# A change to a kernel

A Trainium2 kernel in Tile. Each change is traced through the code before it is run; then its result is given, and at the end why.

## The inputs

The reference program's inputs, by name, type and shape:

~~~text
x: float32 [16, 1024, 256]
adj: int32 [16, 1024, 1024]
L0_gnn_W: float32 [4, 256, 64]
L0_gnn_a_src: float32 [4, 5, 64]
L0_gnn_a_dst: float32 [4, 5, 64]
L0_gnn_bias: float32 [4, 64]
L0_gnn_ln_gamma: float32 [4, 64]
L0_gnn_ln_beta: float32 [4, 64]
L1_gnn_gamma1: float32 [256]
L1_gnn_beta1: float32 [256]
L1_gnn_gamma2: float32 [256]
L1_gnn_beta2: float32 [256]
L1_gnn_W1: float32 [256, 1024]
L1_gnn_b1: float32 [1024]
L1_gnn_W2: float32 [1024, 256]
L1_gnn_b2: float32 [256]
~~~

## The kernel

This version passes the check below. Parts that the changes do not touch are left out, as marked.

~~~python
import math
from contextlib import ExitStack
import concourse.bass as bass
import concourse.tile as tile
from concourse import mybir
from concourse._compat import with_exitstack
from concourse.masks import make_identity
F32 = mybir.dt.float32
BF16 = mybir.dt.bfloat16
I32 = mybir.dt.int32
U8 = mybir.dt.uint8
AF = mybir.ActivationFunctionType
OP = mybir.AluOpType
PSUM = bass.MemoryType.PSUM
P = 128
NEG0 = -1e9
NEG1 = -1e30
EPS_HEAD = 1e-6
# ... lines 19 to 24 stand in the diff
    tc: tile.TileContext,
    x: bass.AP,
    adj: bass.AP,
    w0: bass.AP,
    a_src: bass.AP,
    a_dst: bass.AP,
    bias0: bass.AP,
    lng0: bass.AP,
    lnb0: bass.AP,
    gamma1: bass.AP,
    beta1: bass.AP,
    gamma2: bass.AP,
    beta2: bass.AP,
    w1: bass.AP,
    b1: bass.AP,
    w2: bass.AP,
    b2: bass.AP,
# ... lines 42 to 48 stand in the diff
    DFF = w1.shape[1]
    H1 = 8
    HD = D // H1
    NB = N // P
    DC = D // P
    FC = DFF // P
    HALF = 512
    NH = N // HALF
    BPH = HALF // P
    Q = 32
    TILE = 64
    PAIR = 2
    GB = 2
    QUAD = 4
    NEAR0 = math.sqrt(0.5 - 2.0**-10)
    NEAR1 = math.sqrt(0.5 + 2.0**-10)
# ... lines 65 to 83 stand in the diff
    nc.vector.memset(spread, 0.0)
    for h in range(H0):
        nc.vector.memset(spread[h * Q : h * Q + 1, :], 1.0)
    unit = const.tile([P, Q], F32, name="unit")
    nc.vector.memset(unit, 0.0)
# ... lines 89 to 101 left out
    apart = [const.tile([P, H0, Q], F32, name=f"apart{g}") for g in range(GB)]
    for t in apart:
        nc.vector.memset(t, 0.0)
    terms = ((a_src, nc.sync, w0e[:, :, D + H0 : D + 2 * H0]), (a_dst, nc.scalar, w0e[:, :, D : D + H0]))
    at = one.tile([P, 3, PAIR, HO, T], F32, name="v0")
    vectors = [at[:, i, :, :, :] for i in range(3)] + [one.tile([P, PAIR, HO, T], F32, name="xl")]
    for i, (src, queue, _) in enumerate(terms):
        for pair in range(H0 // PAIR):
            queue.dma_start(
                vectors[i * PAIR + pair].rearrange("p h e t -> p (h e t)"),
                bass.AP(
# ... lines 113 to 117 left out
    def rows(queue, src, name):
        t = const.tile([P, D], F32, name=name)
        queue.dma_start(t, bass.AP(tensor=src.tensor, offset=src.offset, ap=[[0, P], [1, D]]))
        return t
    bias0_r = rows(nc.scalar, bias0, "bias0_r")
    for i, (_, _, dst) in enumerate(terms):
        for c in range(DC):
            t = two.tile([P, H0, HO], F32, name="z")
            for pair in range(H0 // PAIR):
                heads = slice(pair * PAIR, (pair + 1) * PAIR)
                nc.vector.tensor_mul(
                    t[:, heads, :],
# ... lines 130 to 132 left out
            nc.vector.tensor_reduce(dst[:, c, :], t, axis=mybir.AxisListType.X, op=OP.add)
    lng0_r, lnb0_r, b2_r = [
        const.tile([P, D], F32, name=name) for name in ("lng0_r", "lnb0_r", "b2_r")
    ]
    g1_c, be1_c, g2_c, be2_c = [const.tile([P, DC], F32, name=name) for name in ("g1_c", "be1_c", "g2_c", "be2_c")]
# ... lines 138 to 153 stand in the diff
                nc.tensor.matmul(
                    pb[:, f : f + 1],
                    w1_sb[:, c, f * P : (f + 1) * P],
                    be2_c[:, c : c + 1],
# ... lines 158 to 164 stand in the diff
    def power(src, n, name):
        r = small.tile([P, n], F32, name=name)
        nc.gpsimd.tensor_tensor(r, src, mhalf[:, :n], op=OP.pow)
        return r
    def statistics(src, mv):
        st = small.tile([P, 6], F32, name="st")
        nc.vector.bn_stats(st, src)
        nc.vector.bn_aggr(mv, st)
    def minus_mean(mean, r, n):
        t = small.tile([P, n], F32, name=f"t{n}")
        nc.vector.scalar_tensor_tensor(t, mean, -1.0, r, op0=OP.mult, op1=OP.mult)
        return t
    def scale_shift(dst, src, t, r, n):
        for g in range(n):
            nc.scalar.activation(dst[:, g, :], src[:, g, :], AF.Identity, bias=t[:, g : g + 1], scale=r[:, g : g + 1])
    banks0 = [{"busy": False, "readers": [], "taken": i} for i in range(2)]
    def bank0(shape, dtype=F32):
        i = min((i for i in range(2) if not banks0[i]["busy"]), key=lambda i: banks0[i]["taken"])
# ... lines 183 to 189 stand in the diff
        return ps_s.tile(shape, F32, name="ps")
    def transpose_rows(dst, src, scale=None, shift=None):
        pt = side_bank([P, DC, GB, P])
        for g in range(GB):
            for c in range(DC):
                nc.tensor.transpose(pt[:, c, g, :], src[:, g, c * P : (c + 1) * P], ident)
        pt = pt.rearrange("p c g q -> p c (g q)")
        if scale is None:
            nc.scalar.copy(dst, pt)
        else:
            for c in range(DC):
# ... lines 201 to 224 stand in the diff
        nc.sync.dma_start(t, x[b, k * P : (k + count) * P, :].rearrange("(g p) d -> p g d", p=P))
    adj_blocks = {}
    x_blocks = {}
    def load_adj(i):
        b, k = divmod(i, NB)
        if b < B:
            ak = adj_blocks[i] = three.tile([P, N], BF16, name="ak")
            nc.gpsimd.dma_start(ak, adj[b, k * P : (k + 1) * P, :])
    def load_blocks(i):
        b, k = divmod(i, NB // GB)
        if b < B:
            xk = x_blocks[i] = two.tile([P, GB, D], F32, name="xk")
            load_x(xk, b, k * GB, GB)
    def prepare(b, hb, esr, v0, dinv, mask):
        def turn_mask(k):
            i = b * NB + k
            ak = adj_blocks.pop(i)
            pt, _ = bank0([P, NB, P], BF16)
            for j in range(NB):
                nc.tensor.transpose(pt[:, j, :], ak[:, j * P : (j + 1) * P], identb)
            nc.scalar.activation(
                mask[k // BPH][:, :, k % BPH * P : (k % BPH + 1) * P],
                pt,
                AF.Square,
                bias=shift_c,
                scale=-(NEAR0 + NEAR1),
                accum_out=types[:, i : i + 1],
            )
            load_adj(i + 3)
        for k in range(0, NB, GB):
            i = b * (NB // GB) + k // GB
            load_blocks(i + 1)
# ... lines 257 to 265 stand in the diff
            for g in range(GB):
                ph, bank = bank0([P, D + 2 * H0])
                for c in range(DC):
                    nc.tensor.matmul(ph, xT[:, c, g * P : (g + 1) * P], w0e[:, c, :], start=c == 0, stop=c == DC - 1)
                nc.scalar.copy(apart[g][:, :, 0], ph[:, D + H0 : D + 2 * H0])
# ... lines 271 to 284 stand in the diff
        for g in range(GB):
            nc.tensor.transpose(es[:, g, :], apart[g].rearrange("p h q -> p (h q)"), ident)
        nc.scalar.copy(dst, es.rearrange("p g q -> p (g q)"))
        yield from ()
    def values0(v, ph):
        t = two.tile([P, H0, HO], F32, name="z")
        nc.vector.tensor_add(t.rearrange("p h e -> p (h e)"), ph[:, 0:D], bias0_r)
        nc.vector.tensor_mul(v[:, :, 0:HO], t, v[:, :, HO : HO + 1].to_broadcast([P, H0, HO]))
        yield from ()
    def attention0(b, hb, v0, esr, dinv, factors, mask, rinv):
        groups = [(n, pair) for n in range(NH) for pair in range(H0 // PAIR)]
        steps = [(n, hd, j4) for n in range(NH) for hd in range(H0) for j4 in range(0, NB, 4)]
        def spread_factor(n, pair):
            cb = two.tile([P, PAIR, HALF], F32, name="cb")
            pbs = [ps_s.tile([P, HALF], F32, name="ps") for _ in range(PAIR)]
            for e in range(PAIR):
                q = slice((pair * PAIR + e) * Q, (pair * PAIR + e + 1) * Q)
                nc.tensor.matmul(pbs[e], spread[q, :], esr[q, n * HALF : (n + 1) * HALF], start=True, stop=True)
            for e in range(PAIR):
                nc.scalar.activation(cb[:, e, :], pbs[e], AF.Exp, scale=0.99)
            return cb
        def weights(n, hd, j4):
            ps = []
            cb = cbs[n, hd // PAIR]
            for j2 in (j4, j4 + 2):
                p = four.tile([P, 2, HALF], F32, name="p0")
# ... lines 311 to 319 left out
                ps.append(p)
            return ps
        def products(ps, hd, j4, av):
            for i in range(4):
                for q in range(BPH):
                    for at in range(0, P, TILE):
                        nc.tensor.matmul(
                            av[at : at + TILE, q, :],
                            ps[i // 2][:, i % 2, q * P + at : q * P + at + TILE],
                            v0[:, j4 + i, hd, :],
                            start=j4 + i == 0 and q == 0,
# ... lines 331 to 340 stand in the diff
                bank["busy"] = True
            products(ps, hd, j4, av)
            if i + 1 < len(steps):
                ps = weights(*steps[i + 1])
            if j4 == 0 and i + 3 < len(steps) and hd % PAIR == PAIR - 1:
                g = steps[i + 3][0], steps[i + 3][1] // PAIR
                cbs[g] = spread_factor(*g)
            if j4 == NB - 4:
                t = two.tile([P, BPH, HO], F32, name="relu")
                relu = divide0(av, t, rinv[:, n * BPH : (n + 1) * BPH, hd])
# ... lines 351 to 362 stand in the diff
        complete(relu)
        h = o[:, :, hd * HO : (hd + 1) * HO]
        nc.vector.tensor_add(h, h, t)
        if hd % PAIR < PAIR - 1:
            return
        for first in range(hd):
            complete(norms[b, n, first])
        rowwise = [P, BPH, D]
        heads = slice((hd - PAIR + 1) * HO, (hd + 1) * HO)
        oh = o[:, :, heads].rearrange("p g (h e) -> p g h e", e=HO)
        per_head = [P, BPH, PAIR, HO]
        s = small.tile([P, BPH, PAIR], F32, name="s0")
        nc.vector.tensor_reduce(s, oh, axis=mybir.AxisListType.X, op=OP.add)
# ... lines 376 to 388 stand in the diff
        )
        nc.vector.tensor_scalar(v, v, 1.0 / HO, EPS_HEAD, op0=OP.mult, op1=OP.add)
        r = power(v.rearrange("p g e -> p (g e)"), BPH * PAIR, "r0").rearrange("p (g e) -> p g e", e=PAIR)
        pair = o[:, :, heads]
# ... lines 393 to 404 stand in the diff
        v2 = small.tile([P, 2, BPH], F32, name="v2")
# ... lines 406 to 427 stand in the diff
            pt = side_bank([P, GB, DC, P])
            for i in range(GB):
                for c in range(DC):
                    nc.tensor.transpose(pt[:, i, c, :], nT[:, c, (g + i) * P : (g + i + 1) * P], ident)
# ... lines 432 to 438 stand in the diff
        def exponentials(n, quad, jb):
            keys = slice(jb % BPH * P, (jb % BPH + 1) * P)
            of_keys, of_queries = half(jb // BPH)[2], half(n)[2]
            tiles = [ps_s.tile([P, HALF], F32, name="ps") for _ in range(QUAD)]
            for e in range(QUAD):
                q = slice(e * HD, (e + 1) * HD)
                nc.tensor.matmul(tiles[e], of_keys[q, quad, keys], of_queries[q, quad, :], start=True, stop=True)
            ps = []
            for e in range(0, QUAD, PAIR):
                p = six.tile([P, PAIR, HALF], F32, name="p")
                for i in range(PAIR):
                    nc.scalar.activation(p[:, i, :], tiles[e + i], AF.Exp, scale=SCALE1)
                ps.append(p)
            return ps
        def masked(n, quad, jb, ps):
            for p in ps:
                nc.vector.tensor_mul(p, p, mask[n][:, jb, None, :].to_broadcast([P, PAIR, HALF]))
        def products(quad, jb, ps, moved, held):
            values = half(jb // BPH)[1][:, jb % BPH, :, :]
            for e in range(PAIR):
                hd = quad * QUAD + e
                for at, v in ((e, values[:, hd, 0:HD]), (PAIR + e, unit)):
                    nc.tensor.matmul(
                        moved[at * Q : (at + 1) * Q, :], v, ps[0][:, e, :], start=jb == 0, stop=jb == NB - 1
                    )
            for e in range(PAIR):
                hd = quad * QUAD + PAIR + e
                for q in range(BPH):
                    for at in range(0, P, Q):
                        nc.tensor.matmul(
                            held[at : at + Q, q, e, :],
                            ps[1][:, e, q * P + at : q * P + at + Q],
                            values[:, hd, :],
                            start=jb == 0 and e == 0 and q == 0,
                            stop=jb == NB - 1 and e == PAIR - 1 and q == BPH - 1,
# ... lines 474 to 486 stand in the diff
                moved = ps_o.tile([P, HALF], F32, name="po")
                held = ps_o.tile([P, BPH, PAIR, HD + 1], F32, name="po")
            products(quad, jb, ready.pop(i - LAG), moved, held)
            if jb == NB - 1:
# ... lines 491 to 500 stand in the diff
        of_heads = o.rearrange("p k (h e) -> p k h e", e=HD)
        rinv = rinv[:, n * BPH : (n + 1) * BPH, :]
        def divide(first, sums, src):
            heads = slice(quad * QUAD + first, quad * QUAD + first + PAIR)
            nc.vector.reciprocal(rinv[:, :, heads], sums)
# ... lines 506 to 520 stand in the diff
        rowwise = [P, BPH, D]
        nc.vector.tensor_add(o, o, x1)
        mv = small.tile([P, BPH, 2], F32, name="mv1")
        for g in range(BPH):
            statistics(o[:, g, :], mv[:, g, :])
        v = small.tile([P, BPH], F32, name="v1s")
# ... lines 527 to 539 stand in the diff
        yield from ()
    def in_range(values):
        for op, bound in ((OP.max, LOW), (OP.min, HIGH)):
            seen = small.tile([P, NR], F32, name="seen")
            nc.vector.scalar_tensor_tensor(seen, values, bound, values, op0=op, op1=OP.is_equal)
            nc.vector.tensor_tensor(okr, okr, seen, op=OP.min)
    def mlp(b, halves):
        chunks = [(n, q) for n in range(NH) for q in range(0, BPH, GB)]
        def first(yT, q, f, hid):
            ph = ps_s.tile([P, GB * P], F32, name="ps")
            for c in range(DC):
                nc.tensor.matmul(
                    ph,
                    w1_sb[:, c, f * P : (f + 1) * P],
                    yT[:, c, q * P : (q + GB) * P],
# ... lines 555 to 557 left out
            nc.scalar.activation(hid[f // 4][:, f % 4, :], ph, AF.Gelu, bias=b1_sb[:, f : f + 1], scale=1.0)
        def second(n, q, g, hid, x1):
            k = n * BPH + q + g
            complete(halves[n][3])
            po = ps_o.tile([P, D], F32, name="po")
            for f in range(FC):
                nc.tensor.matmul(
                    po,
                    hid[f // 4][:, f % 4, g * P : (g + 1) * P],
                    w2_sb[:, f, :],
                    start=f == 0,
# ... lines 569 to 576 stand in the diff
            x1, yT = halves[n][:2]
            hid = []
            for f in range(FC):
                if f % 4 == 0:
# ... lines 581 to 594 stand in the diff
        mv = small.tile([P, 2], F32, name="mv")
        statistics(z[:, 0, :], mv)
# ... lines 597 to 605 stand in the diff
    norms = {}
    def finish_norms(b, n):
        for chain in [c for at, c in norms.items() if at[:2] == (b, n)]:
            complete(chain)
    place = [[0, 0.0], [0, 0.0]]
    def layer0():
        for b in range(B):
            place[0][:] = b, 0.0
            seen = three.tile([P, NR], F32, name="ranges")
            rinv1 = seen[:, 0 : NB * H1].rearrange("p (k h) -> p k h", h=H1)
            rinv0 = seen[:, NB * H1 : NB * (H1 + H0)].rearrange("p (k h) -> p k h", h=H0)
            factors = seen[:, NB * (H1 + H0) : NR].rearrange("p (k h) -> p k h", h=H0)
            hb = []
            esr = one.tile([P, N], F32, name="esr")
            dinv = two.tile([P, NB, H0], F32, name="dinv")
            v0 = one.tile([P, NB, H0, HO + 1], F32, name="v0")
            mask = [two.tile([P, NB, HALF], U8, name=f"mask{n}") for n in range(NH)]
            yield from prepare(b, hb, esr, v0, dinv, mask)
            handed[b] = seen, rinv1, mask
            yield from attention0(b, hb, v0, esr, dinv, factors, mask, rinv0)
        place[0][:] = B, 0.0
    def layer1():
        for b in range(B):
            place[1][:] = b, 0.0
            seen, rinv1, mask = handed.pop(b)
            def half(n):
                finish_norms(b, n)
                return handed[b, n]
            yT = [two.tile([P, DC, HALF], F32, name="yT") for _ in range(NH)]
            halves = {}
            def done(n, o, heads):
                x1 = handed[b, n][0]
# ... lines 638 to 645 stand in the diff
            in_range(seen)
# ... lines 647 to 652 stand in the diff
        for (start, low), (end, high) in zip(COURSE, COURSE[1:]):
            if done < end:
                return b + low + (high - low) * (done - start) / (end - start)
        return b + COURSE[-1][1]
    for i in range(3):
# ... lines 658 to 674 stand in the diff
    nc.vector.tensor_scalar(right, types, N / 2 + 2.0, None, op0=OP.is_lt)
    nc.vector.tensor_reduce(ok, right, axis=mybir.AxisListType.X, op=OP.min)
    least = const.tile([P, 1], F32, name="least_r")
    nc.vector.tensor_reduce(least, okr, axis=mybir.AxisListType.X, op=OP.min)
    nc.vector.tensor_tensor(ok, ok, least, op=OP.min)
@with_exitstack
def general_path(
    ctx: ExitStack,
    tc: tile.TileContext,
    x: bass.AP,
    adj: bass.AP,
    w0: bass.AP,
    a_src: bass.AP,
    a_dst: bass.AP,
    bias0: bass.AP,
    lng0: bass.AP,
    lnb0: bass.AP,
    gamma1: bass.AP,
    beta1: bass.AP,
    gamma2: bass.AP,
    beta2: bass.AP,
    w1: bass.AP,
    b1: bass.AP,
    w2: bass.AP,
    b2: bass.AP,
    out: bass.AP,
):
    nc = tc.nc
    B, N, D = x.shape
    H0, _, HO = w0.shape
    T = a_src.shape[2]
    DFF = w1.shape[1]
    H1 = 8
    HD = D // H1
    NB = N // P
    DC = D // P
    FC = DFF // P
    HALF = 512
    NH = N // HALF
# ... lines 714 to 718 left out
    const = ctx.enter_context(tc.tile_pool(name="const", bufs=1))
    one = ctx.enter_context(tc.tile_pool(name="one", bufs=1))
    two = ctx.enter_context(tc.tile_pool(name="two", bufs=2))
    three = ctx.enter_context(tc.tile_pool(name="three", bufs=3))
    small = ctx.enter_context(tc.tile_pool(name="small", bufs=4))
    ps_s = ctx.enter_context(tc.tile_pool(name="ps_s", bufs=2, space=PSUM))
    ps_t = ctx.enter_context(tc.tile_pool(name="ps_t", bufs=2, space=PSUM))
    ps_o = ctx.enter_context(tc.tile_pool(name="ps_o", bufs=2, space=PSUM))
    ident = const.tile([P, P], F32, name="ident")
    make_identity(nc, ident)
    sel = const.tile([3 * G, R], BF16, name="sel")
    nc.vector.memset(sel, 0.0)
    for g in range(3):
        nc.vector.tensor_copy(sel[g * G : g * G + R, :], ident[g * G : g * G + R, g * G : g * G + R])
# ... lines 733 to 739 left out
    for name, src in (("asrc", a_src), ("adst", a_dst)):
# ... lines 741 to 747 left out
        avec.append(a)
    def rows(src, name):
        t = const.tile([P, D], F32, name=name)
        nc.scalar.dma_start(t, bass.AP(tensor=src.tensor, offset=src.offset, ap=[[0, P], [1, D]]))
# ... lines 752 to 766 left out
    def rstd(var, eps, n):
        v = small.tile([P, n], F32, name=f"v{n}")
        nc.vector.tensor_scalar(v, var, eps, None, op0=OP.add)
        r = small.tile([P, n], F32, name=f"r{n}")
        nc.gpsimd.tensor_tensor(r, v, mhalf[:, :n], op=OP.pow)
        return r
    def normalise(dst, src):
        st = small.tile([P, 6], F32, name="st")
        nc.vector.bn_stats(st, src)
        mv = small.tile([P, 2], F32, name="mv")
# ... lines 777 to 779 left out
    def norm_affine(dst, src, g, b):
        t = two.tile([P, D], F32, name="na")
# ... lines 782 to 784 left out
    def transpose_rows(dst, src, k):
        pt = ps_t.tile([P, BPH, P], F32, name="pt")
        for c in range(DC):
            nc.tensor.transpose(pt[:, c, :], src[:, k, c * P : (c + 1) * P], ident)
        nc.scalar.copy(dst[:, :, k * P : (k + 1) * P], pt[:, :DC, :])
    def prepare(xb):
        xT = two.tile([P, DC, N], F32, name="fT")
        for k in range(NB):
            transpose_rows(xT, xb, k)
        h = one.tile([P, NB, D], F32, name="h")
        for k in range(NB):
            ph = ps_o.tile([P, D], F32, name="po")
            for c in range(DC):
                nc.tensor.matmul(ph, xT[:, c, k * P : (k + 1) * P], w0f[:, c, :], start=c == 0, stop=c == DC - 1)
            nc.vector.tensor_copy(h[:, k, :], ph)
        hT = one.tile([P, DC, N], F32, name="big")
        for m in range(DC):
            ph = ps_s.tile([P, N], F32, name="ps")
            for n in range(NH):
                cols = slice(n * HALF, (n + 1) * HALF)
                for c in range(DC):
                    nc.tensor.matmul(
                        ph[:, cols], w0f[:, c, m * P : (m + 1) * P], xT[:, c, cols], start=c == 0, stop=c == DC - 1
                    )
            nc.scalar.copy(hT[:, m, :], ph)
        parts = []
        for name, a in zip(("es3", "ed3"), avec):
            pe = ps_s.tile([P, N], F32, name="ps")
# ... lines 813 to 816 left out
            e3 = two.tile([3 * G, N], BF16, name=name)
            rest = one.tile([3 * G, N], F32, name="rest")
# ... lines 819 to 826 left out
            parts.append(e3)
        return h, parts[0], parts[1]
    def masks(b, k, neg1):
        ak = two.tile([P, N], I32, name="ak")
        nc.sync.dma_start(ak, adj[b, k * P : (k + 1) * P, :])
        mt = two.tile([P, T, N], U8, name="mt")
        for t in range(T):
            nc.gpsimd.tensor_scalar(mt[:, t, :], ak, float(t + 1), None, op0=OP.is_equal)
        neg0 = two.tile([P, N], F32, name="neg0")
# ... lines 836 to 838 left out
    def logits0(k, hd, es3, ed3, mt, neg0, sums):
        w = two.tile([P, N], F32, name="w")
        for t in range(T):
            yield
            r = hd * T + t
            e = ps_s.tile([P, N], F32, name="ps")
# ... lines 845 to 860 left out
        p = three.tile([P, N], F32, name="p")
        nc.vector.scalar_tensor_tensor(p, w, 0.01, w, op0=OP.mult, op1=OP.max)
        mx = small.tile([P, 1], F32, name="mx")
        nc.vector.tensor_tensor_reduce(p, p, neg0, 1.0, -3e38, OP.add, OP.max, mx)
        nmx = small.tile([P, 1], F32, name="nmx")
        nc.vector.tensor_scalar(nmx, mx, -1.0, None, op0=OP.mult)
        nc.scalar.activation(p, p, AF.Exp, bias=nmx, scale=1.0, accum_out=sums[:, hd : hd + 1])
        return p
    def after0(k, av, sums, xb, h, x1, nrm):
        rinv = small.tile([P, H0], F32, name="rinv0")
        nc.vector.reciprocal(rinv, sums)
        o = two.tile([P, H0, HO], F32, name="o")
        nc.vector.tensor_mul(o, av, rinv[:, :, None].to_broadcast([P, H0, HO]))
# ... lines 874 to 876 left out
        mv = small.tile([P, H0, 2], F32, name="mv0")
        for hd in range(H0):
            st = small.tile([P, 6], F32, name="st")
# ... lines 880 to 887 left out
        normalise(x1[:, k, :], of)
        norm_affine(nrm[:, k, :], x1[:, k, :], g1_r, be1_r)
    def logits1(k, hd, nT, neg1, sums, mxs):
        c, q = divmod(hd * HD, P)
        s = ps_s.tile([P, N], F32, name="ps")
        for n in range(NH):
            cols = slice(n * HALF, (n + 1) * HALF)
            nc.tensor.matmul(
                s[:, cols], nT[q : q + HD, c, k * P : (k + 1) * P], nT[q : q + HD, c, cols], start=True, stop=True
            )
        p = three.tile([P, N], F32, name="p")
        mx = mxs[:, hd : hd + 1]
        nc.vector.tensor_tensor_reduce(p, s, neg1[:, k, :], SCALE1, -3e38, OP.add, OP.max, mx)
        nmx = small.tile([P, 1], F32, name="nmx")
        nc.vector.tensor_scalar(nmx, mx, -1.0, None, op0=OP.mult)
        nc.scalar.activation(p, p, AF.Exp, bias=nmx, scale=1.0, accum_out=sums[:, hd : hd + 1])
        return p
    def after1(k, av, sums, mxs, x1, xs, yT):
        edge = small.tile([P, H1], F32, name="edge")
        nc.vector.tensor_scalar(edge, mxs, NEG1 / 10, None, op0=OP.is_gt)
        rinv = small.tile([P, H1], F32, name="rinv1")
        nc.vector.reciprocal(rinv, edge)
        nc.vector.tensor_mul(edge, edge, rinv)
        nc.vector.reciprocal(rinv, sums)
        nc.vector.tensor_mul(rinv, rinv, edge)
        o = two.tile([P, H1, HD], F32, name="o")
# ... lines 914 to 920 left out
        pt = ps_t.tile([P, BPH, P], F32, name="pt")
# ... lines 922 to 924 left out
    def mlp(b, yT, xs):
        for n in range(NH):
            cols = slice(n * HALF, (n + 1) * HALF)
            hid = one.tile([P, FC, HALF], F32, name="big")
            for f in range(FC):
                ph = ps_s.tile([P, HALF], F32, name="ps")
# ... lines 931 to 935 left out
            for q in range(BPH):
                k = n * BPH + q
                po = ps_o.tile([P, D], F32, name="po")
# ... lines 939 to 946 left out
    def attention(nheads, width, front, values, after):
        todo = [(k, hd) for k in range(NB) for hd in range(nheads)]
        acc, weights, turned = {}, {}, {}
        def products(k, hd):
            if hd == 0:
                acc[k] = ps_o.tile([P, nheads, width], F32, name="po")
# ... lines 953 to 965 left out
        def turn(k, hd):
            p = weights.pop((k, hd))
            pT = turned[k, hd] = three.tile([P, NB, P], F32, name="pT")
            for g in range(NH):
                pt = ps_t.tile([P, BPH, P], F32, name="pt")
# ... lines 971 to 978 left out
        for i in range(len(todo) + len(stages) - 1):
            running = [f(*todo[i - s]) for s, f in enumerate(stages) if 0 <= i - s < len(todo)]
            while running:
                running = [r for r in running if next(r, running) is not running]
    with tc.For_i(0, B) as b:
# ... lines 984 to 987 left out
        x1 = one.tile([P, NB, D], F32, name="x1")
        nrm = one.tile([P, NB, D], F32, name="nrm")
        nT = two.tile([P, DC, N], F32, name="fT")
# ... lines 991 to 996 left out
        def done0(k, av):
# ... lines 998 to 1001 left out
        yT = two.tile([P, DC, N], F32, name="fT")
# ... lines 1003 to 1013 left out
def tile_two_graph_layers(ctx: ExitStack, tc: tile.TileContext, *args: bass.AP):
# ... lines 1015 to 1019 left out
    with tc.tile_pool(name="ps_v", bufs=1, space=PSUM) as ps_v, tc.tile_pool(name="sb_v", bufs=1) as sb_v:
        ident = sb_v.tile([P, P], F32, name="ident_v")
# ... lines 1022 to 1037 left out
def kernel(**inputs):
# ... lines 1039 to 1048 left out
    arrays, args = {}, []
    for name in _INS:
        a = _np.ascontiguousarray(laid[name])
        arrays[f"in_{name}_dram"] = a
        args.append(nc.dram_tensor(f"in_{name}_dram", a.shape, _mybir.dt.from_np(a.dtype), kind="ExternalInput").ap())
    shape = tuple(laid["x"].shape)
    args.append(nc.dram_tensor("out_0_dram", shape, F32, kind="ExternalOutput").ap())
# ... lines 1056 to 1059 left out
~~~

## The check

Each version is built for the chip and then run in the instruction-level simulator with its race detector on. The run must end, and the outputs must be finite and agree with the reference within bounds. A version can fail by a data race, a semaphore race, a deadlock, NaN or inf, wrong values, a read of memory that it has not written, or a refusal by the build. The simulator fills memory that was never written with NaN and refuses most reads of bytes that still belong to an earlier tile. Tile gives a tile its slot at its first write; tiles of one tag take their slots in the order in which the code first writes them, while other ready work may be reordered; a deadlock over slots is found when the kernel is built. The race detector takes semaphore waits and drains, with what follows from them, as order. Queue order serves between TensorE's matmuls and transposes, except in the row-tile case below; on another engine it does not order a compute instruction's write after an earlier compute instruction's read, whatever the distance. It also counts as data races, when nothing orders them, two engines on one PSUM bank and 32-partition quadrant, reads included; two matmuls from different row tiles of one tiling mode into one bank and quadrant; and two Pool instructions in which different Q7 cores both read or both write the same 16 partitions, the cores being counted from each operand's start partition. A wait on an engine's compute instruction covers its earlier compute instructions. Most reads of SBUF or PSUM bytes last written under another tensor's name are refused, padding included.

## Change 1, to the kernel above

~~~diff
--- before.py
+++ after.py
@@ -19,6 +19,86 @@
 EPS = 1e-5
 LOW = 1e-30
 HIGH = 1e20
+class Engine:
+    def __init__(self, pace, name):
+        self.pace, self.name = pace, name
+    def __getattr__(self, op):
+        method = getattr(getattr(self.pace.nc, self.name), op)
+        def call(*args, **kwargs):
+            self.pace.enter(self.name, op, args, kwargs)
+            return method(*args, **kwargs)
+        return call
+class Ring:
+    def __init__(self, pace, pool, bufs):
+        self.pace, self.pool, self.bufs, self.taken = pace, pool, bufs, {}
+    def tile(self, shape, dtype, name):
+        taken = self.taken.setdefault(name, [])
+        if len(taken) >= self.bufs:
+            self.pace.settle(taken[-self.bufs])
+        t = self.pool.tile(shape, dtype, name=name)
+        self.pace.born(t.tensor.name)
+        self.pace.read[t.tensor.name] = self.ready(name)
+        taken.append(t.tensor.name)
+        return t
+    def ready(self, name, count=1):
+        taken = self.taken.get(name, [])
+        return max([self.pace.through(t) for t in taken[-self.bufs :][:count] if len(taken) >= self.bufs] + [0.0])
+class Pace:
+    LATENCY = {"tensor": 0.2, "scalar": 0.2, "vector": 0.12, "gpsimd": 0.2, "sync": 4.0}
+    def __init__(self, nc):
+        self.nc = nc
+        self.free = dict.fromkeys(self.LATENCY, 0.0)
+        self.written, self.read = {}, {}
+        self.array = self.table = None
+        self.born = self.settle = lambda tile: None
+        for name in self.LATENCY:
+            setattr(self, name, Engine(self, name))
+    def __getattr__(self, name):
+        return getattr(self.nc, name)
+    def through(self, tile):
+        return max(self.written.get(tile, 0.0), self.read.get(tile, 0.0))
+    def now(self):
+        return self.free["tensor"]
+    def cost(self, engine, op, aps, kwargs):
+        n = max(a.free_size() for a in aps)
+        if engine == "tensor":
+            double = aps[1].dtype == F32
+            if op == "transpose":
+                array, t = (P, P), 0.107 if double else 0.054
+            else:
+                array = aps[1].shape[0], aps[1].free_size()
+                t = aps[0].free_size() * (4 if double else 1) / 2400 * (array[0] / P) * (max(array[1], 32) / P)
+            if array != self.array:
+                self.array, t = array, t + 0.1
+            return t
+        if engine == "scalar":
+            t = 0.0
+            func = next((a for a in kwargs.values() if a in (AF.Exp, AF.Gelu)), None)
+            if func is not None and func != self.table:
+                self.table, t = func, 1.28
+            if "accum_out" in kwargs:
+                t += 0.2
+            if n <= 8:
+                return t + 0.1
+            return t + (0.13 + n / 1450 if aps[1].space == PSUM else 0.2 + n / 1050)
+        if engine == "vector":
+            return 0.17 if n <= 16 else 0.075 + n / 960
+        return 0.35 + 0.2 * n
+    def enter(self, engine, op, args, kwargs):
+        aps = [a for a in (*args, *kwargs.values()) if isinstance(a, bass.AP)]
+        out, ins = aps[0].tensor.name, [a.tensor.name for a in aps[1:]]
+        if op == "dma_start":
+            start = max(self.now(), self.through(out))
+            self.written[out] = start + self.LATENCY["sync"]
+            return
+        start = max([self.free[engine], self.read.get(out, 0.0)] + [self.written.get(i, 0.0) for i in ins if i != out])
+        end = self.free[engine] = start + self.cost(engine, op, aps, {**kwargs, "func": args[2] if len(args) > 2 else None})
+        self.written[out] = max(self.written.get(out, 0.0), end + self.LATENCY[engine])
+        if "accum_out" in kwargs:
+            out = kwargs["accum_out"].tensor.name
+            self.written[out] = max(self.written.get(out, 0.0), end + self.LATENCY[engine])
+        for i in ins:
+            self.read[i] = max(self.read.get(i, 0.0), end)
 @with_exitstack
 def fast_path(
     ctx: ExitStack,
@@ -42,7 +122,7 @@
     out: bass.AP,
     ok: bass.AP,
 ):
-    nc = tc.nc
+    nc = Pace(tc.nc)
     B, N, D = x.shape
     H0, _, HO = w0.shape
     T = a_src.shape[2]
@@ -65,19 +145,17 @@
     SCALE1 = 1.0 / math.sqrt(HD)
     assert H0 * HO == D and PAIR * HO == P and H0 * Q == P and DC * P == D and NB * P == N
     const = ctx.enter_context(tc.tile_pool(name="const", bufs=1))
-    one = ctx.enter_context(tc.tile_pool(name="one", bufs=1))
-    two = ctx.enter_context(tc.tile_pool(name="two", bufs=2))
-    three = ctx.enter_context(tc.tile_pool(name="three", bufs=3))
-    four = ctx.enter_context(tc.tile_pool(name="four", bufs=4))
-    six = ctx.enter_context(tc.tile_pool(name="six", bufs=6))
-    small = ctx.enter_context(tc.tile_pool(name="small", bufs=3))
-    ps_s = ctx.enter_context(tc.tile_pool(name="ps_s", bufs=4, space=PSUM))
-    ps_a = ctx.enter_context(tc.tile_pool(name="ps_a", bufs=1, space=PSUM))
-    ps_o = ctx.enter_context(tc.tile_pool(name="ps_o", bufs=2, space=PSUM))
+    def ring(name, bufs, **kwargs):
+        return Ring(nc, ctx.enter_context(tc.tile_pool(name=name, bufs=bufs, **kwargs)), bufs)
+    one, two, three, four, six = [ring(n, i) for n, i in (("one", 1), ("two", 2), ("three", 3), ("four", 4), ("six", 6))]
+    small = ring("small", 3)
+    ps_s = ring("ps_s", 4, space=PSUM)
+    ps_a = ring("ps_a", 1, space=PSUM)
+    ps_o = ring("ps_o", 2, space=PSUM)
     E = mybir.EngineType
     ctx.enter_context(tc.manual_schedule(engines={E.PE, E.Activation, E.DVE, E.Pool}))
     ident = const.tile([P, P], F32, name="ident")
-    make_identity(nc, ident)
+    make_identity(nc.nc, ident)
     identb = const.tile([P, P], BF16, name="identb")
     nc.vector.tensor_copy(identb, ident)
     spread = const.tile([P, P], F32, name="spread")
@@ -138,16 +216,18 @@
     w1_sb = const.tile([P, DC, DFF], F32, name="w1_sb")
     w2_sb = const.tile([P, FC, D], F32, name="w2_sb")
     b1_sb = const.tile([P, FC], F32, name="b1_sb")
+    def at_time(t):
+        return lambda: t
     def later_weights():
         for t, src in ((lng0_r, lng0), (lnb0_r, lnb0), (b2_r, b2)):
             nc.sync.dma_start(t, bass.AP(tensor=src.tensor, offset=src.offset, ap=[[0, P], [1, D]]))
         for t, src in ((g1_c, gamma1), (be1_c, beta1), (g2_c, gamma2), (be2_c, beta2)):
             nc.sync.dma_start(t, src.rearrange("(c p) -> p c", p=P))
         nc.sync.dma_start(b1_sb, b1.rearrange("c p -> p c"))
-        yield 6.0
+        yield "tensor", at_time(nc.now() + 6.0)
         nc.sync.dma_start(w1_sb, w1.rearrange("(c p) f -> p c f", p=P))
         nc.sync.dma_start(w2_sb, w2.rearrange("(c p) d -> p c d", p=P))
-        yield 24.0
+        yield "tensor", at_time(nc.now() + 24.0)
         pb = ps_o.tile([P, FC], F32, name="po")
         for f in range(FC):
             for c in range(DC):
@@ -158,7 +238,7 @@
                     start=c == 0,
                     stop=c == DC - 1,
                 )
-        yield 3.5
+        yield "vector", pb
         nc.vector.tensor_add(b1_sb, b1_sb, pb)
         for c in range(DC):
             nc.vector.tensor_scalar(w1_sb[:, c, :], w1_sb[:, c, :], g2_c[:, c : c + 1], None, op0=OP.mult)
@@ -183,7 +263,11 @@
         for chain in banks0[i]["readers"]:
             complete(chain)
         banks0[i].update(readers=[], taken=1 + max(bank["taken"] for bank in banks0))
-        return ps_a.tile(shape, dtype, name=f"acc{i}"), banks0[i]
+        return ps_a.tile(shape, dtype, f"acc{i}"), banks0[i]
+    def bank0_ready():
+        return min(ps_a.ready(f"acc{i}") for i in range(2) if not banks0[i]["busy"])
+    def side_ready():
+        return bank0_ready() if place[1][1] < ATTN1 else ps_s.ready("ps")
     def side_bank(shape):
         if place[1][1] < ATTN1:
             return bank0(shape)[0]
@@ -201,24 +285,43 @@
                 nc.scalar.activation(
                     dst[:, c, :], pt[:, c, :], AF.Identity, bias=shift[:, c : c + 1], scale=scale[:, c : c + 1]
                 )
-    clock = [0.0]
     chains = []
-    def begin(chain, wait):
-        chains.append([clock[0] + wait, chain])
+    def when(needs):
+        return max([n() if callable(n) else nc.written.get(n.tensor.name, 0.0) for n in needs] + [0.0])
+    running, users = [], {}
+    def uses(chain, tile):
+        users.setdefault(tile, []).append(chain)
+    def born(tile):
+        if running:
+            uses(running[-1], tile)
+    def settle(tile):
+        for chain in users.pop(tile, []):
+            if chain not in running:
+                complete(chain)
+    nc.born, nc.settle = born, settle
+    def begin(chain, engine, *needs):
+        for n in needs:
+            if not callable(n):
+                uses(chain, n.tensor.name)
+        chains.append([chain, engine, needs])
     def run(item):
-        wait = next(item[1], None)
-        if wait is None:
+        running.append(item[0])
+        step = next(item[0], None)
+        running.pop()
+        if step is None:
             chains.remove(item)
         else:
-            item[0] = clock[0] + wait
-    def advance(cost):
-        clock[0] += cost
-        for item in list(chains):
-            if item[0] <= clock[0]:
-                run(item)
+            item[1:] = step[0], step[1:]
+    def advance():
+        for _ in range(2):
+            for item in list(chains):
+                if item in chains and when(item[2]) <= max(nc.now(), nc.free[item[1]]):
+                    run(item)
+    def waits(chain):
+        return any(item[0] is chain for item in chains)
     def complete(chain):
         for item in list(chains):
-            if item[1] is chain:
+            if item[0] is chain:
                 while item in chains:
                     run(item)
     def load_x(t, b, k, count):
@@ -257,9 +360,9 @@
             xk = x_blocks.pop(i)
             xT = one.tile([P, DC, GB * P], F32, name="xT")
             transpose_rows(xT, xk)
-            yield 0.45
+            yield 0.45, bank0_ready
             turn_mask(k)
-            yield 0.5
+            yield 0.5, bank0_ready, xT
             if k % BPH == 0:
                 finish_norms(b - 1, k // BPH)
                 hb.append(one.tile([P, BPH, D], F32, name=f"hb{k // BPH}"))
@@ -271,14 +374,14 @@
                 nc.scalar.activation(v0[:, k + g, :, HO], ph[:, D : D + H0], AF.Exp)
                 nc.scalar.activation(dinv[:, k + g, :], ph[:, D : D + H0], AF.Exp, scale=-0.99)
                 bank["readers"] = [values0(v0[:, k + g, :, :], ph)]
-                begin(bank["readers"][0], 1.0)
+                begin(bank["readers"][0], "vector", ph)
                 nc.scalar.copy(hb[-1][:, (k + g) % BPH, :], ph[:, 0:D])
-                yield 0.9
+                yield 0.9, bank0_ready
                 if g == 0:
                     turn_mask(k + 1)
-                    yield 0.5
+                    yield 0.5, bank0_ready, xT
             turning = turn_sources(esr[:, k * P : (k + GB) * P])
-            begin(turning, 0.4)
+            begin(turning, "tensor", bank0_ready, *apart)
         complete(turning)
     def turn_sources(dst):
         es, _ = bank0([P, GB, P])
@@ -331,10 +434,10 @@
                             stop=j4 + i == NB - 1 and q == BPH - 1,
                         )
         cbs = {groups[0]: spread_factor(*groups[0])}
-        yield 1.0
+        yield 1.0,
         nc.vector.tensor_copy(factors, v0[:, :, :, HO])
         ps = weights(*steps[0])
-        yield 1.0
+        yield 1.0, bank0_ready, *ps
         for i, (n, hd, j4) in enumerate(steps):
             if j4 == 0:
                 av, bank = bank0([P, BPH, HO + 1])
@@ -351,12 +454,12 @@
                 norms[b, n, hd] = after0(b, n, hd, t, relu, hb[n])
                 bank["busy"] = False
                 bank["readers"] = [relu]
-                begin(relu, 2.3)
-                begin(norms[b, n, hd], 3.8)
-            yield 2.0
+                begin(relu, "vector", av)
+                begin(norms[b, n, hd], "vector", lambda: nc.now() + 1.0 if waits(relu) else 0.0, t)
+            yield (2.0, *ps, *([bank0_ready] if j4 == NB - 4 else []))
     def divide0(av, t, rinv):
         nc.vector.reciprocal(rinv, av[:, :, HO])
-        yield 0.3
+        yield "scalar", rinv
         for q in range(BPH):
             nc.scalar.activation(t[:, q, :], av[:, q, 0:HO], AF.Relu, scale=rinv[:, q : q + 1])
     def after0(b, n, hd, t, relu, o):
@@ -376,13 +479,13 @@
         nc.vector.scalar_tensor_tensor(
             oh, s[:, :, :, None].to_broadcast(per_head), -1.0 / HO, oh, op0=OP.mult, op1=OP.add
         )
-        yield 1.2
+        yield "scalar", o
         sq = one.tile([P, BPH, PAIR * HO], F32, name="sq")
         nc.scalar.activation(sq, o[:, :, heads], AF.Square)
         if hd == H0 - 1:
             xl = one.tile(rowwise, F32, name="xl")
             load_x(xl, b, n * BPH, BPH)
-        yield 1.5
+        yield "vector", sq
         v = small.tile([P, BPH, PAIR], F32, name="v0s")
         nc.vector.tensor_reduce(
             v, sq.rearrange("p g (h e) -> p g h e", e=HO), axis=mybir.AxisListType.X, op=OP.add
@@ -393,12 +496,12 @@
         nc.vector.tensor_mul(pair, pair, lng0_r[:, None, heads].to_broadcast([P, BPH, PAIR * HO]))
         if hd == H0 - 1:
             nc.vector.tensor_add(xl, xl, lnb0_r[:, None, :].to_broadcast(rowwise))
-        yield 2.0
+        yield "vector", r
         nc.vector.tensor_mul(oh, oh, r[:, :, :, None].to_broadcast(per_head))
         if hd < H0 - 1:
             return
         nc.vector.tensor_add(o, o, xl)
-        yield 1.0
+        yield "vector", o
         mv = small.tile([P, BPH, 2], F32, name="mv0")
         for g in range(BPH):
             statistics(o[:, g, :], mv[:, g, :])
@@ -406,22 +509,23 @@
         nc.vector.tensor_scalar(v2[:, 0, :], mv[:, :, 1], 1.0 + EPS, EPS * EPS, op0=OP.mult, op1=OP.add)
         nc.vector.tensor_scalar(v2[:, 1, :], mv[:, :, 1], EPS, None, op0=OP.add)
         r2 = power(v2.rearrange("p i g -> p (i g)"), 2 * BPH, "r2")
-        yield 4.0
+        yield "vector", r2
         t = minus_mean(mv[:, :, 0], r2[:, 0:BPH], BPH)
         ratio = small.tile([P, BPH], F32, name="ratio")
         nc.vector.tensor_mul(ratio, v2[:, 0, :], r2[:, 0:BPH])
         nc.vector.tensor_mul(ratio, ratio, r2[:, BPH : 2 * BPH])
-        yield 1.5
+        yield "scalar", t
         normed = one.tile(rowwise, F32, name="sq")
         scale_shift(normed, o, t, r2, BPH)
-        yield 2.5
+        yield "tensor", normed, side_ready
         nT = two.tile([P, DC, HALF], F32, name="nT")
         for g in range(0, BPH, GB):
             transpose_rows(nT[:, :, g * P : (g + GB) * P], normed[:, g : g + GB, :], g1_c, be1_c)
-            yield 1.2
+            yield "tensor", normed, side_ready
         x1 = three.tile(rowwise, F32, name="x1")
         for g in range(BPH):
             nc.scalar.mul(x1[:, g, :], normed[:, g, :], ratio[:, g : g + 1])
+        yield "tensor", nT, side_ready
         v1 = three.tile([P, BPH, H1, HD + 1], F32, name="v1")
         nc.vector.memset(v1[:, :, :, HD], 1.0)
         for g in range(0, BPH, GB):
@@ -432,7 +536,7 @@
             nc.scalar.copy(
                 v1[:, g : g + GB, :, 0:HD], pt.rearrange("p g c (h e) -> p g (c h) e", e=HD)
             )
-            yield 0.8
+            yield "tensor", nT, side_ready
         handed[b, n] = x1, v1, nT
     def attention1(half, mask, rinv, done):
         steps = [(n, quad, jb) for n in range(NH) for quad in range(H1 // QUAD) for jb in range(NB)]
@@ -474,13 +578,17 @@
                         )
         LAG = 2
         ready = {}
+        def logits_ready():
+            return ps_s.ready("ps", QUAD)
+        def outs_ready():
+            return ps_o.ready("po", 2)
         for i in range(len(steps) + LAG):
             if i < len(steps):
                 ready[i] = exponentials(*steps[i])
             if 0 <= i - 1 < len(steps):
                 masked(*steps[i - 1], ready[i - 1])
             if i < LAG:
-                yield 1.0
+                yield 1.0, logits_ready
                 continue
             n, quad, jb = steps[i - LAG]
             if jb == 0:
@@ -491,10 +599,10 @@
                 if quad == 0:
                     o = one.tile([P, BPH, D], F32, name="o0")
                 chain = heads_out(n, quad, moved, held, o, rinv)
-                begin(chain, 0.0)
+                begin(chain, "vector", held, moved, o)
                 if quad == H1 // QUAD - 1:
                     done(n, o, chain)
-            yield 2.5
+            yield (2.5, logits_ready, *ready.get(i - LAG + 1, ()), *([outs_ready] if jb == NB - 1 else []))
     def heads_out(n, quad, moved, held, o, rinv):
         oT = two.tile([P, HALF], F32, name="oT1")
         nc.scalar.copy(oT, moved)
@@ -506,15 +614,15 @@
             nc.vector.tensor_mul(
                 of_heads[:, :, heads, :], src, rinv[:, :, heads][:, :, :, None].to_broadcast([P, BPH, PAIR, HD])
             )
-        yield 0.0
+        yield "vector", held
         divide(PAIR, held[:, :, :, HD], held[:, :, :, 0:HD])
-        yield 1.5
+        yield "tensor", oT, side_ready
         pt = side_bank([P, BPH, QUAD, Q])
         for q in range(BPH):
             nc.tensor.transpose(
                 pt[:, q, :, :].rearrange("p e z -> p (e z)"), oT[:, q * P : (q + 1) * P], ident
             )
-        yield 1.5
+        yield "vector", pt
         divide(0, pt[:, :, PAIR:, 0], pt[:, :, 0:PAIR, :])
     def finish1(o, x1, yT, heads):
         complete(heads)
@@ -527,13 +635,12 @@
         nc.vector.tensor_scalar(v, mv[:, :, 1], EPS, None, op0=OP.add)
         r = power(v, BPH, "r1")
         nc.vector.tensor_add(x1, x1, o)
-        yield 2.0
-        yield 2.0
+        yield "vector", r
         t = minus_mean(mv[:, :, 0], r, BPH)
-        yield 1.5
+        yield "scalar", t
         scale_shift(o, o, t, r, BPH)
         for g in range(0, BPH, GB):
-            yield 2.5
+            yield "tensor", o, side_ready
             transpose_rows(yT[:, :, g * P : (g + GB) * P], o[:, g : g + GB, :])
     def add_bias2(x1):
         nc.vector.tensor_add(x1, x1, b2_r[:, None, :].to_broadcast([P, BPH, D]))
@@ -569,8 +676,12 @@
                     stop=f == FC - 1,
                 )
                 if f == FC // 2 - 1:
-                    yield 1.75
-            begin(last_norm(b, k, po, x1[:, q + g, :]), 1.5)
+                    yield 1.75,
+            begin(last_norm(b, k, po, x1[:, q + g, :]), "vector", po)
+        def units_ready():
+            return ps_s.ready("ps", 2)
+        def before_ready():
+            return ps_o.ready("po")
         before = []
         for n, q in chunks:
             complete(halves[n][2])
@@ -581,14 +692,14 @@
                     hid.append(three.tile([P, 4, GB * P], F32, name="hid"))
                 first(yT, q, f, hid)
                 if f % 2 == 1:
-                    yield 1.75
+                    yield (1.75, *((before_ready,) if f < 2 * GB and before else (units_ready, yT)))
                     if f < 2 * GB and before:
                         yield from second(*before.pop(0))
-                        yield 1.75
+                        yield 1.75, units_ready
             before = [(n, q, g, hid, x1) for g in range(GB)]
         for part in before:
             yield from second(*part)
-            yield 1.75
+            yield 1.75, before_ready
     def last_norm(b, k, po, x1):
         z = four.tile([P, 1, D], F32, name="z")
         nc.vector.tensor_add(z[:, 0, :], po, x1)
@@ -597,9 +708,9 @@
         v = small.tile([P, 1], F32, name="v")
         nc.vector.tensor_scalar(v, mv[:, 1:2], EPS, None, op0=OP.add)
         r = power(v, 1, "r")
-        yield 3.5
+        yield "vector", r
         t = minus_mean(mv[:, 0:1], r, 1)
-        yield 1.5
+        yield "scalar", t
         scale_shift(z, z, t, r, 1)
         nc.sync.dma_start(out[b, k * P : (k + 1) * P, :], z[:, 0, :])
     handed = {}
@@ -638,8 +749,8 @@
                 chain = finish1(o, x1, yT[n], heads)
                 bias = add_bias2(x1)
                 halves[n] = x1, yT[n], chain, bias
-                begin(chain, 6.0)
-                begin(bias, 20.0 + 20.0 * n)
+                begin(chain, "vector", lambda: nc.now() + 1.0 if waits(heads) else 0.0, o)
+                begin(bias, "vector", at_time(nc.now() + 24.0), x1)
             yield from attention1(half, mask, rinv1, done)
             complete(weights_of_later)
             yield from mlp(b, halves)
@@ -647,6 +758,7 @@
     WORK0 = NB // GB * 3.25 + 2.0 + NB * H0 // 2 * 2.0
     ATTN1 = 2.0 + 2.5 * (NH * NB * H1 // QUAD)
     WORK1 = ATTN1 + NB // GB * (1.75 * FC / 2 + 3.5 * GB)
+    SLACK = 0.12
     COURSE = [(0.0, 1.0), (ATTN1, 1.45), (WORK1 - 18.0, 2.0), (WORK1, 2.0)]
     def wanted():
         b, done = place[1]
@@ -658,17 +770,25 @@
         load_adj(i)
     load_blocks(0)
     weights_of_later = later_weights()
-    begin(weights_of_later, 3.0)
-    streams = [layer0(), layer1()]
+    begin(weights_of_later, "tensor", at_time(3.0))
+    streams, needs = [layer0(), layer1()], [(), ()]
     while any(streams):
-        lead = streams[0] and (place[0][0] + place[0][1] / WORK0 < wanted() or not streams[1])
-        which = 0 if lead else 1
-        cost = next(streams[which], None)
-        if cost is None:
-            streams[which] = None
+        (b0, done0), target = place[0], wanted()
+        at0 = b0 + done0 / WORK0
+        which = 0 if streams[0] and (at0 < target or not streams[1]) else 1
+        if all(streams):
+            late = [when(n) - nc.now() for n in needs]
+            other = 1 - which
+            allowed = at0 < min(target + SLACK, place[1][0] + 2.05) if other == 0 else at0 > target - SLACK
+            if allowed and late[which] > max(late[other], 0.0) + 0.3:
+                which = other
+        step = next(streams[which], None)
+        if step is None:
+            streams[which], needs[which] = None, ()
         else:
-            place[which][1] += cost
-            advance(cost)
+            place[which][1] += step[0]
+            needs[which] = step[1:]
+        advance()
     while chains:
         run(chains[0])
     right = const.tile([P, B * NB], F32, name="right")
~~~

### Trace

1. Hunks in order.
- New classes `Engine`, `Ring`, `Pace`: wrappers that estimate times and forward each call.
- `nc = Pace(tc.nc)`.
- Pools `one`...`six`, `small`, `ps_s`, `ps_a`, `ps_o` become `Ring`s with the same `bufs`; `make_identity(nc.nc, ...)`.
- `later_weights` yields conditions; touches `pb` (tag `po`), `b1_sb`, `w1_sb`.
- `bank0` passes its name positionally; `bank0_ready`, `side_ready` added.
- Chain runner rewritten: `when`, `born`, `settle`, `begin`, `advance`, `waits`.
- `prepare`: new yields; `values0` and `turning` start on readiness (`acc0`, `acc1`, `apart`).
- `attention0`, `divide0`, `after0`: new yields, one added before `v1`; `norms` starts through a lambda on `relu`.
- `attention1`, `heads_out`, `finish1`: new yields; `finish1` starts through a lambda on `heads`.
- `mlp`, `last_norm`, `layer1`: new yields, `bias` at now + 24.
- Main loop: `SLACK` lets the streams swap; `advance()` runs every trip.

2. What can change. No instruction, shape or pool size is altered; PSUM stays 4 + 2 + 2 = 8 banks. Tile derives its semaphores from trace order, so the risk is the order itself: a read traced before its writer, an overwrite before a read, or slot reuse against fixed engine order under `manual_schedule`.

3. Does the Python trace break? `Ring.tile(shape, dtype, name)` gets a name at every printed call. In `enter`, `aps[0]` is the output and `aps[1]` exists for matmul, transpose and activation; `memset` on vector uses only `n`. `at_time(nc.now() + 6.0)` is callable, so `when` accepts it. `yield 1.0,` gives `step[1:] == ()`. `bank0_ready` takes `min` over banks that are not busy: `bank["busy"] = True` holds one bank per head and is cleared at `j4 == NB - 4` before the next `av`, so the set is never empty. Lines 814 to 826 and similar belong to `general_path`, which is untouched.

4. Can a generator be entered twice? `settle` skips `chain in running`. `complete(relu)` from `after0`: `relu` allocates nothing, so it cannot call back. `after0` of head 1 completes `norms[b, n, 0]`; head 0 returns at `hd % PAIR < PAIR - 1` without allocating. Head 3 completes heads 0 to 2; head 1 then allocates `s0`, `sq`, `v0s`, `r0`, whose earlier users are finished or removed by `users.pop`. `advance` guards with `item in chains`.

5. Late-bound `relu` in `lambda: nc.now() + 1.0 if waits(relu) else 0.0, t`. The name is rebound at the next head, so the lambda may test the wrong chain. The effect is on timing only: `after0` opens with `complete(relu)` on its own argument before `tensor_add(h, h, t)`. Tag `relu` has 2 slots; `t` of head 2 settles head 0's `t`, and `begin` registered `norms[b, n, 0]` as its user, so the reader is traced before the slot is reused.

6. `apart` is `const`, outside `settle`. Can iteration k + 2 overwrite `apart[0]` before `turning` of k reads it? Trace with banks A, B: g = 0 `ph` takes A, `turn_mask(k+1)` takes B, g = 1 `ph` takes A. Then `begin(turning, "tensor", bank0_ready, *apart)` with no yield, and the next iteration runs `transpose_rows` and yields. At each `advance` the test is `when(needs) <= max(nc.now(), nc.free["tensor"])`, which is `nc.now()`.
- `written[apart[1]]` is the end of the scalar copy plus 0.2, after the g = 1 matmuls end plus 0.2.
- `bank0_ready` is the `min` of `through` of the two newest bank tiles.

7. Batch 0 by hand. `wanted()` gives 0 + 1.0, `at0 < 1`, so `which = 0`. Swapping needs `at0 > target - SLACK` = 0.88, which `prepare` (first 13 of `WORK0` = 13 + 2 + 32 = 47 for NB = 8, H0 = 4) never reaches. Only layer0 moves PE time. Let T be the end of the g = 1 matmuls.
- Scalar: the `apart[1]` copy starts at max(free, T + 0.2), costs 0.1, so `written` ≥ T + 0.5. Then two Exp at 0.1 each and the `hb` copy at 0.13 + 256/1450 = 0.31 (D = PAIR·HO·H0/2 = 256).
- Next iteration: `side_bank` uses `bank0` since `place[1][1]` = 0 < `ATTN1`; oldest is B, last used by `turn_mask(k+1)`, whose Square was traced on scalar before the `apart[1]` copy. Four fp32 transposes cost 4·0.107 + 0.1 = 0.53, so PE reaches about T + 0.53 or later. The first test is marginal: `bank0_ready` is now min of B (being copied to `xT`, late) and A (`ph`, read by the `hb` copy to about T + 0.8 and by `values0`). It fails.
- After the yield, `turn_mask(k)` takes A. `enter` starts its transposes at `read.get(out)`, seeded by `self.ready(name)`. Because `taken.append` follows, that is `through` of the old `ph`, so PE jumps past about T + 0.8 and adds 8·0.054. New `bank0_ready`: A is read by a Square of 1024 elements (0.13 + 0.71 + 0.2, ending far ahead); B is read by the `xT` copy, 512 elements, 0.13 + 0.35 = 0.48, starting after the `hb` copy at about T + 0.8, ending near T + 1.3.

8. Second test, numbers. PE: A free at the later of the `hb` copy end (T + 0.2 + 0.1 + 0.2 + 0.31 = T + 0.81) and `values0`'s `tensor_add` (vector, from T + 0.2 or later, 0.075 + 256/960 = 0.34, but `bank0` may only trace it now). PE ends at about T + 0.81 + 0.43 = T + 1.24. B's `through` = T + 0.81 + 0.48 = T + 1.29. 1.29 > 1.24, so `turning` stays waiting on both passes. Any scalar backlog from the Square of `turn_mask(k+1)` shifts both figures equally, since both follow the `hb` copy on scalar; the margin of 0.05 remains unless the vector read is later. That read is traced at the `advance` after `yield 0.9, bank0_ready` or the next one, on a lightly loaded engine, ending before T + 0.9.

9. The stream is resumed regardless of `needs`, as no swap is allowed. It reaches g = 0: `ph, bank = bank0(...)` takes B, matmuls, then `nc.scalar.copy(apart[g][:, :, 0], ...)` overwrites `apart[0]`. Is `turning` completed first? `bank0` completes only `readers`; `settle` acts on Ring tiles, and `apart` is never settled; the only `complete(turning)` is after the loop. Lines 261 to 265 show `finish_norms` and `hb`, nothing on `turning`. So the transposes later read block k + 2's terms for `esr` columns of block k. Tile orders that read after the new write: no race, and all bytes are written.

10. What follows. `esr` feeds `Exp(scale=0.99)` in `spread_factor`, so values stay finite and `ok` checks only ranges and types; the fast result stands with wrong weights. A `turning` delayed past the loop end is still likely run before `spread_factor`; the last is completed, and earlier ones fire within their next iteration. A leftover would read unwritten `esr`, a lesser chance.

11. Remaining places. `finish1` completes `heads` of quad 1 only; quad 0's chain holds `po` slots and is registered through `held, moved, o`, so quad 1's `moved` allocation settles it. `bias` is completed in `second`. `last_norm` is settled through `po` and `z`; `in_range(seen)` follows `mlp`. `hb` reuse keeps `finish_norms(b - 1, ...)`. Layer1's `handed.pop(b)` needs `prepare(b)` done; target ≥ b + 1 minus 0.12 ensures it. Layer0's cap of b + 2.05 could allocate `mask` for b + 2 only at `place[0][0] = b + 2`, as before near target 2.0; SLACK lets `turn_mask` write it during `mlp`, after attention1's reads.

12. Weighing. The unguarded `apart` overwrite is met first, in batch 0, but rests on an estimated margin of 0.05 in the model and on inferred shapes. A slot deadlock from chains without `settle` cover is possible but not shown. The forecast is wrong finite values, with a pass next if `turning` fires at the second test.

Verdict before the run: it gives wrong values (chance of passing: 40 in 100).

### Result

The version read memory that it had not written, or went out of bounds.

~~~text
RuntimeError: Attempt to read data for sbuf tensor esr_170 (id: 40) accessed memory that's uninitialized
~~~

## Trying a fix

Step 10's lesser outcome, resting on steps 6 and 9: `esr_170` (id 40) still had unwritten columns because a non-final `turning` was pending when `spread_factor` read them. The single `complete(turning)` covers only the last. Completing each before `apart` is overwritten cures both outcomes.

~~~diff
--- before.py
+++ after.py
@@ -367,4 +367,6 @@
                 finish_norms(b - 1, k // BPH)
                 hb.append(one.tile([P, BPH, D], F32, name=f"hb{k // BPH}"))
+            if k:
+                complete(turning)
             for g in range(GB):
                 ph, bank = bank0([P, D + 2 * H0])
~~~

Every block's transposes are now traced before `apart` is rewritten, and all of `esr` before `spread_factor`. The call stands before `ph` takes a bank, so the alternation of `acc0` and `acc1` holds, and `bank0` still completes pending `values0` readers. No tile or pool size changes. A second fault may be hidden: `SLACK` lets layer 0 run ahead, and `x1` has only three slots, which could end in a slot deadlock or refused read. Chance of passing: 80 in 100.

The patched version passed the check.

The run bears out the cause: with each non-final `turning` completed before `apart` is rewritten, the read of unwritten `esr` is gone, and the feared slot fault did not show. It was not run on a chip. The patch cures the fault. It gives up deferring a chain past the next block's first `ph`, whatever its readiness condition says. The late-bound `relu` in the `norms` lambda is unmended, but affects timing only.

## Why change 1 failed

The deciding rule comes from the code: `settle` guards slot reuse, and in the changed code, for a deferred chain whose readiness condition is re-evaluated, only a forced `complete` ensures that its writes are traced before the reader of its output. Before the change, `begin(turning, 0.4)` fired at the next `yield 0.45`, so each chain ran before `apart` was rewritten.

A chip would be harmed too (not run), since the matmul would read stale SBUF bytes.

The trace in hindsight. Step 10 went wrong: "earlier ones fire within their next iteration. A leftover would read unwritten `esr`, a lesser chance." This was assumed, not traced.

Steps 7 and 8 tested only the first two yields; their figures (1.29 against 1.24) recount correctly. Step 7's 0.53 for the four transposes does not: the matmul before them already set `array` to (128, 128), so no 0.1 is added and the cost is 4·0.107 = 0.43, which leaves the first test failing. Step 9 found `apart[0]` overwritten but missed that the overwrite also raises `nc.written` for `apart`, which `when` reads live, so the chain's own condition recedes. Tracing the remaining three yields would likely have shown the chain still waiting, and no `advance` lies between the end of `prepare` and the first `spread_factor`. Step 10's "is still likely run before `spread_factor`", said of a chain delayed past the loop end, was therefore false as well.

Step 12 ranked wrongly. The overwrite comes first in trace order, but wrong values are judged on the outputs, while an unwritten read stops the run. Step 10's "the fast result stands" rested on lines that are left out. Only the unwritten read showed in the run; completing every chain after the loop would have removed it and could have left the overwrite of `apart`.

To carry over. When deferred chains move from fixed delays to readiness conditions that are re-evaluated, test the condition at every yield of the loop, including after its inputs are rewritten. Check that every writer chain, not only the last one bound to the name, is sure to be traced before a reader of its output and before its own inputs are rewritten; where the condition does not ensure this, force it with `complete`.
